# Two-layer decoder with attention, inner dynamics, ternary FFN and routed experts

A Trainium2 kernel in raw Bass, and a series of changes to it. Each change is traced through the code, then its result is given.

The kernel holds 1024 tokens as eight tiles of 128 partitions, in token-major buffers such as `X`, `R` and `A` and feature-major ones such as `XT`, `CT` and `LT`. Each stage (norm, projections, attention, inner steps, feed-forward, experts) is one `nc.Block` in which the tensor engine fills PSUM banks, the scalar and vector engines empty them, and the pool engine takes powers, products and copies in SBUF. Inside a block, counted semaphores order the engines, and many engines end by waiting for their own last writes. `stage_block` clears and frees the semaphores of the stage before when the next one opens. The first inputs arrive in `load_inputs` through the sync and scalar queues, and the first `small_attention` waits for the loads listed in `later`.

## The inputs

The reference program's inputs, by name, type and shape:

~~~text
x: float32 [16, 64, 128]
ctx_1024: float32 [16, 64, 128]
L0_attn_qkv_w: float32 [128, 384]
L0_attn_qkv_b: float32 [384]
L0_attn_out_w: float32 [128, 128]
L0_attn_out_b: float32 [128]
L0_attn_g_attn: float32 [128]
L0_attn_b_attn: float32 [128]
L0_attn_g1: float32 [128]
L0_attn_b1: float32 [128]
L0_attn_g2: float32 [128]
L0_attn_b2: float32 [128]
L0_attn_w_ctx: float32 [128, 128]
L0_attn_w_x: float32 [128, 128]
L0_attn_b_inl: float32 [128]
L0_attn_ff_w1: float32 [128, 512]
L0_attn_ff_b1: float32 [512]
L0_attn_ff_w2: float32 [512, 128]
L0_attn_ff_b2: float32 [128]
L0_xattn_Wq: float32 [128, 128]
L0_xattn_Wkv: float32 [128, 16]
L0_xattn_Wo: float32 [128, 128]
L0_ffn_w1: float32 [512, 128]
L0_ffn_conv_w: float32 [512, 1, 3]
L0_ffn_conv_b: float32 [512]
L0_ffn_w2: float32 [128, 512]
L1_attn_w_qkv: float32 [16, 3, 128, 64]
L1_attn_w_o: float32 [1024, 128]
L1_xattn_w_q: float32 [128, 128]
L1_xattn_w_k: float32 [128, 128]
L1_xattn_w_v: float32 [128, 128]
L1_xattn_w_o: float32 [128, 128]
L1_ffn_wq: float32 [128, 128]
L1_ffn_wk: float32 [128, 128]
L1_ffn_wv: float32 [128, 128]
L1_ffn_wo: float32 [128, 128]
L1_ffn_w_router: float32 [128, 8]
L1_ffn_wg: float32 [8, 128, 384]
L1_ffn_wu: float32 [8, 128, 384]
L1_ffn_wd: float32 [8, 384, 128]
L1_ffn_g1: float32 [128]
L1_ffn_g2: float32 [128]
~~~

## The kernel

This version passes the check below. Parts that the changes do not touch are left out, as marked.

~~~python
from contextlib import ExitStack, contextmanager
import numpy as np
import concourse.bass as bass
from concourse import mybir
F32 = mybir.dt.float32
BF16 = mybir.dt.bfloat16
F32R = mybir.dt.float32r
U32 = mybir.dt.uint32
ALU = mybir.AluOpType
ACT = mybir.ActivationFunctionType
AX = mybir.AxisListType.X
P = 128
B, S, D = 16, 64, 128
NTOK = B * S
NT = NTOK // P
HALF = NTOK // 2
TH = NT // 2
H, HD = 16, 8
FF = 512
NC = FF // P
NP1, N1 = 8, 64
NE, HID = 8, 384
HC = HID // P
NPAR = 14 + 2 * NC
ROUND = 1.5 * 2.0**23
MASKED = -1e30
class Chip:
    def __init__(self, nc, stack):
        self.nc, self.stack, self.buf = nc, stack, {}
        self.current, self.past, self.stage = [], [], 0
    def sb(self, name, shape, dt=F32):
        self.buf[name] = self.stack.enter_context(self.nc.sbuf_tensor(name, [P, *shape], dt))
        return self.buf[name]
    def __getitem__(self, name):
        return self.buf[name]
def stage_semaphores(nc, ch, *names):
    sems = [nc.alloc_semaphore(f"{n}_{ch.stage}") for n in names]
    ch.current += sems
    return sems
@contextmanager
def stage_block(nc, ch):
    if ch.past:
        nc.clear_and_free_semaphores(ch.past)
    with nc.Block() as block:
        yield block
    ch.past, ch.current = ch.current, []
    ch.stage += 1
def tile_cols(t, n=P):
    return bass.ds(t * n, n)
def load_inputs(nc, ch, ins, cst):
    def line(v):
        return v.rearrange("(a n) -> a n", a=1)
    def row(v):
# ... lines 54 to 56 left out
        (ch["X"][:, :, :], ins["x"].rearrange("(t b) s d -> (b s) t d", b=2)),
        (ch["identf"][:, :], cst["identf"]),
        (ch["wqkv0"][:, :], ins["L0_attn_qkv_w"]),
        (ch["causalf"][:, :], cst["causal"]), (ch["head_of"][:, :], cst["head_of"]),
        (ch["rows"][:, 0, :], row(ins["L0_attn_qkv_b"][2 * D:3 * D])),
    ]
    for n, name in enumerate(["L0_attn_g_attn", "L0_attn_b_attn", "L0_attn_g1", "L0_attn_b1", "L0_attn_g2",
                              "L0_attn_b2", "L0_attn_b_inl", "L0_attn_out_b", "L1_ffn_g1", "L1_ffn_g2"]):
        first.append((prow[n:n + 1, :], line(ins[name])))
    for n in range(4):
        for b in range(2):
            first.append((prow[10 + n:11 + n, 64 * b:64 * b + 64], line(ins["L0_attn_qkv_b"][64 * n:64 * n + 64])))
    first.append((prow[14:14 + NC, :], ins["L0_attn_ff_b1"].rearrange("(c p) -> c p", p=P)))
    first.append((prow[14 + NC:NPAR, :], ins["L0_ffn_conv_b"].rearrange("(c p) -> c p", p=P)))
    later = [
        (ch["wo0"][:, :], ins["L0_attn_out_w"]),
        (ch["rows"][:, 1, :], row(ins["L0_attn_out_b"])),
        (ch["wctx"][:, :], ins["L0_attn_w_ctx"]), (ch["wx"][:, :], ins["L0_attn_w_x"]),
        (ch["ffw1"][:, :], ins["L0_attn_ff_w1"]),
        (ch["ffw2"][:, :, :], ins["L0_attn_ff_w2"].rearrange("(c p) d -> p c d", p=P)),
        (ch["rows"][:, 2, :], row(ins["L0_attn_ff_b2"])),
# ... lines 78 to 86 left out
        (ch["ywo"][:, 2, :], ins["L1_xattn_w_v"]), (ch["ywo"][:, 3, :], ins["L1_xattn_w_o"]),
        (ch["mwq"][:, :], ins["L1_ffn_wq"]), (ch["mwk"][:, :], ins["L1_ffn_wk"]),
        (ch["mwv"][:, :], ins["L1_ffn_wv"]), (ch["mwo"][:, :], ins["L1_ffn_wo"]),
        (ch["wrout"][:, :], ins["L1_ffn_w_router"]),
    ]
    for e in range(2):
        for n, name in enumerate(("L1_ffn_wg", "L1_ffn_wu")):
            later.append((ch["We"][:, e, n * HID:(n + 1) * HID], ins[name][e]))
        later.append((ch["Wd"][:, e, :, :], ins["L1_ffn_wd"][e].rearrange("(c p) d -> p c d", p=P)))
    ch.arriving, ch.all_arrived = nc.alloc_semaphore("arriving"), 16 * len(later)
    with ExitStack() as st:
        loaded, small_done, ones_set, turned, kept = stage_semaphores(
            nc, ch, "loaded", "small_done", "ones_set", "turned", "kept")
        psum = ch["psum"]
        block = st.enter_context(stage_block(nc, ch))
        all_loaded = 16 * len(first)
        @block.sync
        def _(sp):
            for dst, src in first[0::2]:
                sp.dma_start(dst, src).then_inc(loaded, 16)
            for dst, src in later:
                sp.dma_start(dst, src).then_inc(ch.arriving, 16)
        @block.gpsimd
        def _(pool):
            pool.memset(ch["minus_half"][:, :], -0.5).then_inc(small_done, 1)
            pool.memset(ch["Qd"][:, :, :, :], 0.0).then_inc(small_done, 1)
            pool.memset(ch["Vd"][:, :, :, :, :], 0.0).then_inc(small_done, 1)
            pool.wait_ge(loaded, all_loaded)
            pool.tensor_copy(ch["identb"][:, :], ch["identf"][:, :]).then_inc(small_done, 1)
            pool.tensor_copy(ch["causal"][:, :], ch["causalf"][:, :]).then_inc(small_done, 1)
            pool.wait_ge(small_done, 5)
        @block.scalar
        def _(act):
            for dst, src in first[1::2]:
                act.dma_start(dst, src).then_inc(loaded, 16)
            act.wait_ge(turned, 1)
            act.activation(ch["params"][:, :], psum[:, 6, 0:NPAR], ACT.Copy).then_inc(kept, 1)
            act.wait_ge(kept, 1)
        @block.vector
        def _(dve):
            dve.memset(ch["ones"][:, :], 1.0).then_inc(ones_set, 1)
            dve.wait_ge(ones_set, 1)
        @block.tensor
        def _(pe):
            pe.wait_ge(loaded, all_loaded)
            pe.transpose(psum[:, 6, 0:NPAR], prow[0:NPAR, :], ch["identf"][0:NPAR, 0:NPAR]).then_inc(turned, 1)
def norm(nc, ch, src, dst, featT=None, gain=None, shift=None, eps=1e-5, rms=False, out=None):
    psum, par = ch["psum"], ch["params"]
    mv, rstd, var = ch["mv"], ch["rstd"], ch["var"]
    with ExitStack() as st:
        stats_done, agg_done, var_done, root_done, normed, turned, stored = stage_semaphores(
            nc, ch, "stats_done", "agg_done", "var_done", "root_done", "normed", "turned", "stored")
        block = st.enter_context(stage_block(nc, ch))
        @block.vector
        def _(dve):
            for t in range(NT):
                dve.bn_stats(ch["stats"][:, t, :], src[:, t, :]).then_inc(stats_done, 1)
            for t in range(NT):
                dve.wait_ge(stats_done, t + 1)
                dve.bn_aggr(mv[:, t, :], ch["stats"][:, t, :]).then_inc(agg_done, 1)
            dve.wait_ge(agg_done, NT)
            if rms:
                dve.tensor_tensor(var[:, :], mv[:, :, 0], mv[:, :, 0], ALU.mult).then_inc(var_done, 1)
                dve.wait_ge(var_done, 1)
                dve.scalar_tensor_tensor(out=var[:, :], in0=var[:, :], scalar=eps, in1=mv[:, :, 1], op0=ALU.add,
                                         op1=ALU.add).then_inc(var_done, 1)
            else:
                dve.tensor_scalar(var[:, :], mv[:, :, 1], eps, None, ALU.add).then_inc(var_done, 2)
            dve.wait_ge(root_done, 1)
            for t in range(NT):
                if rms:
                    dve.tensor_scalar(dst[:, t, :], src[:, t, :], rstd[:, t:t + 1], None, ALU.mult).then_inc(normed, 1)
                else:
                    dve.tensor_scalar(dst[:, t, :], src[:, t, :], mv[:, t, 0:1], rstd[:, t:t + 1], ALU.subtract,
                                      ALU.mult).then_inc(normed, 1)
            dve.wait_ge(normed, NT)
        @block.gpsimd
        def _(pool):
            pool.wait_ge(var_done, 2)
            pool.tensor_tensor(rstd[:, :], var[:, :], ch["minus_half"][:, :], ALU.pow).then_inc(root_done, 1)
        if featT is not None:
            @block.tensor
            def _(pe):
                for half in range(2):
                    for i in range(TH):
                        t = half * TH + i
                        pe.wait_ge(normed, t + 1)
                        mm = pe.transpose(psum[:, half, i * P:(i + 1) * P], dst[:, t, :], ch["identf"][:, :])
                    mm.then_inc(turned, 1)
            @block.scalar
            def _(act):
                for half in range(2):
                    act.wait_ge(turned, half + 1)
                    cols = featT[:, half * HALF:(half + 1) * HALF]
                    scale = par[:, gain:gain + 1] if gain is not None else 1.0
                    bias = par[:, shift:shift + 1] if shift is not None else 0.0
                    act.activation(cols, psum[:, half, :], ACT.Identity, scale=scale, bias=bias).then_inc(stored, 1)
                act.wait_ge(stored, 2)
        if out is not None:
            @block.sync
            def _(sp):
                rows = out.rearrange("(t b) s d -> (b s) t d", b=2)
                for half in range(2):
                    sp.wait_ge(normed, TH * (half + 1))
                    sp.dma_start(rows[:, half * TH:(half + 1) * TH, :], dst[:, half * TH:(half + 1) * TH, :])\
                        .then_inc(stored, 16)
                sp.wait_ge(stored, 32)
def small_qkv(nc, ch, wq, wk, wv, srcq, srckv, bias=False, rotated=None):
    psum, par = ch["psum"], ch["params"]
    QK = (ch["QP"], ch["KP"])
    def packed(src, b):
        return src[:, :].rearrange("p (t b s) -> p b t s", b=2, s=S)[:, b]
    with ExitStack() as st:
        qk_done, qk_kept, v_done, v_kept, rot_done, rot_kept, mixed, mixed_k = stage_semaphores(
            nc, ch, "qk_done", "qk_kept", "v_done", "v_kept", "rot_done", "rot_kept", "mixed", "mixed_k")
        block = st.enter_context(stage_block(nc, ch))
# ... lines 203 to 213 left out
        def _(pe):
            four(pe, (wq, wk), qk_done)
            for half in range(2):
                for i in range(TH):
                    mm = pe.matmul(psum[:, 4 + half, i * P:(i + 1) * P], srckv[:, tile_cols(half * TH + i)], wv,
                                   start=True, stop=True)
                mm.then_inc(v_done, 1)
            if rotated is not None:
                four(pe, rotated, rot_done, qk_kept)
        @block.scalar
        def _(act):
            for n in range(4):
                act.wait_ge(qk_done, n + 1)
                act.activation(QK[n // 2][:, n % 2, :], psum[:, n, :], ACT.Identity,
                               bias=par[:, 10 + n:11 + n] if bias else 0.0).then_inc(qk_kept, 1)
            if rotated is not None:
                for n in range(4):
                    act.wait_ge(rot_done, n + 1)
                    act.activation(ch["rot"][:, n, :], psum[:, n, :], ACT.Copy).then_inc(rot_kept, 1)
                act.wait_ge(rot_kept, 4)
            act.wait_ge(qk_kept, 4)
        @block.vector
        def _(dve):
            for half in range(2):
                dve.wait_ge(v_done, half + 1)
                v = ch["V"][:, half * TH:(half + 1) * TH, :]
                p = psum[:, 4 + half, :].rearrange("p (t d) -> p t d", d=D)
                if bias:
                    dve.tensor_tensor(v, p, ch["rows"][:, 0, :].unsqueeze(1).to_broadcast([P, TH, D]), ALU.add)\
                        .then_inc(v_kept, 1)
                else:
                    dve.tensor_copy(v, p).then_inc(v_kept, 1)
            if rotated is not None:
                for n in range(4):
                    x = QK[n // 2][:, n % 2, :].rearrange("p (t s) -> p t s", s=S)
                    r = ch["rot"][:, n, :].rearrange("p (t s) -> p t s", s=S)
                    dve.wait_ge(qk_kept, n + 1)
                    dve.tensor_tensor(x, x, ch["cos"][:, :].unsqueeze(1).to_broadcast([P, NT, S]), ALU.mult)\
                        .then_inc(mixed, 1)
                    dve.wait_ge(mixed_k, n + 1)
                    dve.wait_ge(mixed, 2 * n + 1)
                    dve.tensor_tensor(x, x, r, ALU.add).then_inc(mixed, 1)
                dve.wait_ge(mixed, 8)
            dve.wait_ge(v_kept, 2)
        if rotated is not None:
            @block.gpsimd
            def _(pool):
                for n in range(4):
                    r = ch["rot"][:, n, :].rearrange("p (t s) -> p t s", s=S)
                    pool.wait_ge(rot_kept, n + 1)
                    pool.tensor_tensor(r, r, ch["sin"][:, :].unsqueeze(1).to_broadcast([P, NT, S]), ALU.mult)\
                        .then_inc(mixed_k, 1)
def small_attention(nc, ch, causal=False, zero_keys=0, arrivals=False):
    psum = ch["psum"]
    scale = float(HD) ** -0.5
    Qd, Kx, Vd, Pr, Pn, PT, mx, den, rden = (ch[n] for n in ("Qd", "Kx", "Vd", "Pr", "Pn", "PT", "mx", "den", "rden"))
    pad, AT = ch["pad"], ch["AT"]
    with ExitStack() as st:
        (keys_spread, query_placed, scores_done, max_done, pad_max, centred, exp_done, pad_done, sum_done, sum_pad,
         inverse_done, probs_done, turned, turned_kept, values_placed, pv_done, out_kept) = stage_semaphores(
            nc, ch, "keys_spread", "query_placed", "scores_done", "max_done", "pad_max", "centred", "exp_done",
            "pad_done", "sum_done", "sum_pad", "inverse_done", "probs_done", "turned", "turned_kept",
            "values_placed", "pv_done", "out_kept")
        block = st.enter_context(stage_block(nc, ch))
        def rounds(eng, before, step):
            before()
            step(0, 0)
            with eng.Fori(0, NT // 2 - 2) as i:
                step(2 * i + 1, 1)
                step(2 * i + 2, 0)
            for t in range(NT - 3, NT):
                step(t, t % 2)
        def has(t, ahead):
            return not isinstance(t, int) or 0 <= t + ahead < NT
        if arrivals:
            @block.sync
            def _(sp):
                sp.wait_ge(ch.arriving, ch.all_arrived)
        @block.gpsimd
        def _(pool):
            def spread_keys(t, s):
                pool.wait_ge(scores_done, t + 1)
                k = ch["KP"][:, :, tile_cols(t, S)]
                pool.tensor_tensor(Kx[:, s, :, :, :], k.unsqueeze(2).to_broadcast([P, 2, 8, S]),
                                   ch["head_of"][:, :].unsqueeze(1).unsqueeze(3).to_broadcast([P, 2, 8, S]),
                                   ALU.mult).then_inc(keys_spread, 1)
            def normalise(t, s):
                pool.wait_ge(inverse_done, t + 1)
                pool.wait_ge(turned, t + 1)
                pool.tensor_tensor(Pn[:, s, :, :], Pr[:, s, :, :],
                                   rden[:, s, :].unsqueeze(2).to_broadcast([P, H, S]), ALU.mult)\
                    .then_inc(probs_done, 1)
            def before():
                pool.sem_inc(probs_done, 2)
                spread_keys(0, 0)
                spread_keys(1, 1)
                spread_keys(2, 0)
            def step(t, s):
                normalise(t, s)
                if has(t, 3):
                    spread_keys(t + 3, 1 - s)
            rounds(pool, before, step)
        @block.scalar
        def _(act):
# ... lines 318 to 323 left out
            def place_values(t, s):
                act.wait_ge(pv_done, t + 1)
                for b in range(2):
                    for odd in range(2):
                        src = ch["V"][64 * b:64 * b + 64, bass.ds(t, 1), :].rearrange(
                            "p a (g m o d) -> p (a g) m o d", g=4, m=2, o=2)[:, :, :, odd, :]
                        dst = Vd[64 * odd:64 * odd + 64, s, b, :, :].rearrange("p g (a d) -> p g a d", d=HD)
                        act.activation(dst[:, :, odd:odd + 7:6, :], src, ACT.Copy).then_inc(values_placed, 1)
            def exponentials(t, s):
                act.wait_ge(centred, t + 3)
# ... lines 334 to 336 left out
            def keep_turned(t, s):
                act.wait_ge(turned, t + 3)
                act.wait_ge(pv_done, t + 1)
                for m in range(2):
                    act.activation(PT[:, s, 4 * m:4 * m + 4, :].rearrange("p h q -> p (h q)"), psum[:, 4 + m, :],
                                   ACT.Copy).then_inc(turned_kept, 1)
            def keep_out(t, s):
                act.wait_ge(pv_done, t + 3)
                act.activation(AT[:, tile_cols(t)], psum[:, 6 + s, 0:P], ACT.Copy).then_inc(out_kept, 1)
            def before():
                act.sem_inc(out_kept, 2)
# ... lines 348 to 403 left out
        def _(pe):
# ... lines 405 to 423 left out
            def values(t, s):
                pe.wait_ge(turned_kept, 2 * t + 4)
                pe.wait_ge(values_placed, 4 * t + 4)
                pe.wait_ge(out_kept, t + 1)
                for b in range(2):
                    for m in range(2):
                        for g in range(4):
                            mm = pe.matmul(psum[32 * g:32 * g + 32, 6 + s, 64 * b:64 * b + 64], Vd[:, s, b, g, 32 * m:32 * m + 32],
                                           PT[:, s, 2 * g + m, 64 * b:64 * b + 64], start=(m == 0), stop=(m == 1))
                mm.then_inc(pv_done, 1)
            def before():
                pe.sem_inc(scores_done, 2)
# ... lines 436 to 446 left out
            values(NT - 1, (NT - 1) % 2)
def project_add(nc, ch, wo, dst, adds, featT=None, feat_bias=None):
    psum, AT = ch["psum"], ch["AT"]
    with ExitStack() as st:
        proj_done, added, feat_done, feat_kept = stage_semaphores(nc, ch, "proj_done", "added", "feat_done",
                                                                  "feat_kept")
        block = st.enter_context(stage_block(nc, ch))
        @block.tensor
        def _(pe):
            for half in range(2):
                for i in range(TH):
                    mm = pe.matmul(psum[:, half, i * P:(i + 1) * P], AT[:, tile_cols(half * TH + i)], wo,
                                   start=True, stop=True)
                mm.then_inc(proj_done, 1)
            if featT is not None:
                for half in range(2):
                    pe.matmul(psum[:, 2 + half, :], wo, AT[:, half * HALF:(half + 1) * HALF], start=True, stop=True)\
                        .then_inc(feat_done, 1)
        @block.vector
        def _(dve):
            n = 0
            for half in range(2):
                dve.wait_ge(proj_done, half + 1)
                cols = slice(half * TH, (half + 1) * TH)
                cur = psum[:, half, :].rearrange("p (t d) -> p t d", d=D)
                for a in adds:
                    if n and cur is not None and n % len(adds):
                        dve.wait_ge(added, n)
                    term = a[:, cols, :] if len(a.shape) == 3 else a.unsqueeze(1).to_broadcast([P, TH, D])
                    dve.tensor_tensor(dst[:, cols, :], cur, term, ALU.add).then_inc(added, 1)
                    cur = dst[:, cols, :]
                    n += 1
            dve.wait_ge(added, n)
        if featT is not None:
            @block.scalar
            def _(act):
                for half in range(2):
                    act.wait_ge(feat_done, half + 1)
                    act.activation(featT[:, half * HALF:(half + 1) * HALF], psum[:, 2 + half, :], ACT.Identity,
                                   bias=ch["params"][:, feat_bias:feat_bias + 1]).then_inc(feat_kept, 1)
                act.wait_ge(feat_kept, 2)
def inner_steps(nc, ch, steps=8, dt=0.1):
    psum, xs, ctx = ch["psum"], ch["XT"], ch["LT"]
    with ExitStack() as st:
        w, u, drift, slowed, pulled = (st.enter_context(nc.sbuf_tensor(n, [P, 2, HALF], F32))
                                       for n in ("w", "u", "drift", "slowed", "pulled"))
        pre_done, tanh_done, speed_done, state_done, parts_done, drift_done = (
            stage_semaphores(nc, ch, f"{n}0", f"{n}1") for n in
            ("pre_done", "tanh_done", "speed_done", "state_done", "parts_done", "drift_done"))
        (cleared,) = stage_semaphores(nc, ch, "cleared")
        block = st.enter_context(stage_block(nc, ch))
        def half_of(a, h):
            return a[:, h * HALF:(h + 1) * HALF]
        @block.tensor
        def _(pe):
            with pe.Fori(0, steps) as i:
                for h in range(2):
                    pe.wait_ge(tanh_done[h], i + 1)
                    pe.matmul(psum[:, h, :], ch["wctx"][:, :], half_of(ctx, h), start=True, stop=False)
                    pe.wait_ge(state_done[h], i + 1)
                    pe.matmul(psum[:, h, :], ch["wx"][:, :], half_of(xs, h), start=False, stop=True)\
                        .then_inc(pre_done[h], 1)
        @block.scalar
        def _(act):
            def parts(h, i):
                act.wait_ge(state_done[h], i + 1)
                act.wait_ge(drift_done[h], i + 1)
                act.activation(slowed[:, h, :], w[:, h, :], ACT.Copy, scale=1.0 - dt).then_inc(parts_done[h], 1)
                act.activation(pulled[:, h, :], half_of(xs, h), ACT.Copy, scale=dt * dt).then_inc(parts_done[h], 1)
            def squash(h, i):
                act.wait_ge(pre_done[h], i + 1)
                act.wait_ge(speed_done[h], i + 1)
                act.activation(u[:, h, :], psum[:, h, :], ACT.Tanh, bias=ch["params"][:, 6:7])\
                    .then_inc(tanh_done[h], 1)
            for h in range(2):
                act.sem_inc(tanh_done[h], 1)
            act.wait_ge(cleared, 1)
            parts(0, 0)
            with act.Fori(0, steps) as i:
                squash(0, i)
                parts(1, i)
                squash(1, i)
                parts(0, i + 1)
        @block.gpsimd
        def _(pool):
            def drifts(h, i):
                pool.wait_ge(parts_done[h], 2 * i + 2)
                pool.wait_ge(speed_done[h], i + 1)
                pool.tensor_tensor(drift[:, h, :], slowed[:, h, :], pulled[:, h, :], ALU.subtract)\
                    .then_inc(drift_done[h], 1)
            pool.memset(w[:, :, :], 0.0).then_inc(cleared, 1)
            for h in range(2):
                pool.sem_inc(drift_done[h], 1)
            drifts(0, 0)
            with pool.Fori(0, steps) as i:
                drifts(1, i)
                drifts(0, i + 1)
        @block.vector
        def _(dve):
            for h in range(2):
                dve.sem_inc(speed_done[h], 1)
                dve.sem_inc(state_done[h], 1)
            with dve.Fori(0, steps) as i:
                for h in range(2):
                    dve.wait_ge(tanh_done[h], i + 2)
                    dve.wait_ge(drift_done[h], i + 2)
                    dve.scalar_tensor_tensor(out=w[:, h, :], in0=u[:, h, :], scalar=dt * dt, in1=drift[:, h, :],
                                             op0=ALU.mult, op1=ALU.add).then_inc(speed_done[h], 1)
                    dve.wait_ge(speed_done[h], i + 2)
                    dve.tensor_tensor(half_of(xs, h), half_of(xs, h), w[:, h, :], ALU.add)\
                        .then_inc(state_done[h], 1)
def turn_add(nc, ch, featT, dst, add):
    psum = ch["psum"]
    with ExitStack() as st:
        turned, added = stage_semaphores(nc, ch, "turned", "added")
        block = st.enter_context(stage_block(nc, ch))
        @block.tensor
        def _(pe):
            for half in range(2):
                for i in range(TH):
                    mm = pe.transpose(psum[:, half, i * P:(i + 1) * P], featT[:, tile_cols(half * TH + i)],
                                      ch["identf"][:, :])
                mm.then_inc(turned, 1)
        @block.vector
        def _(dve):
            for half in range(2):
                dve.wait_ge(turned, half + 1)
                cols = slice(half * TH, (half + 1) * TH)
                dve.tensor_tensor(dst[:, cols, :], psum[:, half, :].rearrange("p (t d) -> p t d", d=D),
                                  add[:, cols, :], ALU.add).then_inc(added, 1)
            dve.wait_ge(added, 2)
def gelu_mlp(nc, ch, x0, x2, dst):
    psum, XT = ch["psum"], ch["XT"]
    with ExitStack() as st:
        hidden = st.enter_context(nc.sbuf_tensor("hidden", [P, NC, NTOK], F32))
        up_done, gelu_done, down_done, rest_done, added = stage_semaphores(
            nc, ch, "up_done", "gelu_done", "down_done", "rest_done", "added")
        absum_done, total_done, scaled, ternary, ctx_turned, ctx_kept, yw_turned, ternary_turned, ready, prepared, w_high = \
            stage_semaphores(nc, ch, "absum_done", "total_done", "scaled", "ternary", "ctx_turned", "ctx_kept",
                             "yw_turned", "ternary_turned", "ready", "prepared", "w_high")
        block = st.enter_context(stage_block(nc, ch))
        @block.tensor
        def _(pe):
            def up(half):
                for c in range(NC):
                    if half:
                        pe.wait_ge(gelu_done, c + 1)
                    pe.matmul(psum[:, c, :], ch["ffw1"][:, c * P:(c + 1) * P], XT[:, half * HALF:(half + 1) * HALF],
                              start=True, stop=True).then_inc(up_done, 1)
# ... lines 596 to 603 left out
            for half in range(2):
                for i in range(TH):
                    mm = pe.transpose(psum[:, 6 + half, i * P:(i + 1) * P], ch["C"][:, half * TH + i, :],
                                      ch["identf"][:, :])
                mm.then_inc(ctx_turned, 1)
            pe.wait_ge(absum_done, 2)
            pe.matmul(psum[:, 5, 0:2], ch["ones"][:, :], ch["absum"][:, :], start=True, stop=True).then_inc(total_done, 1)
            up(1)
            pe.wait_ge(ctx_kept, 1)
            for i in range(4):
                mm = pe.transpose(psum[:, 6, i * P:(i + 1) * P], ch["ywo"][:, i, :], ch["identf"][:, :])
            mm.then_inc(yw_turned, 1)
            down(0)
            pe.wait_ge(ternary, 2)
            pe.wait_ge(ctx_kept, 2)
            for m in range(2):
                for c in range(NC):
                    at = m * FF // 2 + c * 64
                    mm = pe.transpose(psum[:, 7, at:at + 64].bitcast(BF16), ch["wtern"][:, m, c * P:(c + 1) * P],
                                      ch["identb"][:, :])
            mm.then_inc(ternary_turned, 1)
            pe.wait_ge(scaled, 1)
            down(1)
        @block.scalar
        def _(act):
            def gelu(half):
                for c in range(NC):
                    act.wait_ge(up_done, half * NC + c + 1)
                    act.activation(hidden[:, c, half * HALF:(half + 1) * HALF], psum[:, c, :], ACT.Gelu,
                                   bias=ch["params"][:, 14 + c:15 + c]).then_inc(gelu_done, 1)
            gelu(0)
            for half in range(2):
                act.wait_ge(ctx_turned, half + 1)
                act.activation(ch["CT"][:, half * HALF:(half + 1) * HALF], psum[:, 6 + half, :], ACT.Copy)\
                    .then_inc(ctx_kept, 1)
            gelu(1)
            act.wait_ge(yw_turned, 1)
            act.activation(ch["yw"][:, :], psum[:, 6, :], ACT.Copy).then_inc(ready, 1)
            act.wait_ge(ternary_turned, 1)
            act.activation(ch["wternT"][:, :, :].rearrange("p m f -> p (m f)"), psum[:, 7, :].bitcast(BF16), ACT.Copy)\
                .then_inc(ready, 1)
            act.wait_ge(ready, 2)
        @block.vector
        def _(dve):
            w1, w2 = ch["bw1"][:, :, :].rearrange("p c d -> p (c d)"), ch["bw2"][:, :]
            for m, w in enumerate((w1, w2)):
                dve.tensor_reduce(ch["absum"][:, m:m + 1], w, AX, ALU.add, apply_absolute_value=True)\
                    .then_inc(absum_done, 1)
            dve.tensor_tensor(dst[:, :, :], x0[:, :, :], x2[:, :, :], ALU.add).then_inc(rest_done, 1)
            dve.wait_ge(rest_done, 1)
            dve.tensor_tensor(dst[:, :, :], dst[:, :, :], ch["rows"][:, 2, :].unsqueeze(1).to_broadcast([P, NT, D]),
                              ALU.add).then_inc(rest_done, 1)
            dve.wait_ge(total_done, 1)
            dve.tensor_scalar(ch["wmean"][:, :], psum[:, 5, 0:2], 1.0 / (FF * D), 1e-5, ALU.mult, ALU.max)\
                .then_inc(scaled, 1)
            dve.wait_ge(scaled, 1)
            dve.reciprocal(ch["winv"][:, :], ch["wmean"][:, :]).then_inc(scaled, 1)
            dve.wait_ge(scaled, 2)
            for m, w in enumerate((w1, w2)):
                dve.tensor_scalar(w, w, ch["winv"][:, m:m + 1], ROUND, ALU.mult, ALU.add).then_inc(scaled, 1)
                dve.wait_ge(scaled, 3 + 2 * m)
                dve.tensor_scalar(w, w, -ROUND, 1.0, ALU.add, ALU.min).then_inc(scaled, 1)
                dve.wait_ge(scaled, 4 + 2 * m)
                dve.tensor_scalar(ch["wtern"][:, m, :], w, -1.0, None, ALU.max).then_inc(ternary, 1)
            dve.wait_ge(rest_done, 2)
            for half in range(2):
                dve.wait_ge(down_done, half + 1)
                cols = slice(half * TH, (half + 1) * TH)
                dve.tensor_tensor(dst[:, cols, :], psum[:, 4 + half, :].rearrange("p (t d) -> p t d", d=D),
                                  dst[:, cols, :], ALU.add).then_inc(added, 1)
            dve.wait_ge(added, 2)
        @block.gpsimd
        def _(pool):
            for m in range(2):
                pool.tensor_copy(ch["xwkr"][:, m, :].rearrange("p (h d) -> p h d", d=HD),
                                 ch["xwkv"][:, m * HD:(m + 1) * HD].unsqueeze(1).to_broadcast([P, H, HD]))\
                    .then_inc(prepared, 1)
            for m, w in enumerate(("mwq", "mwk")):
                src = ch[w][:, :].rearrange("p (h r d) -> p h r d", r=2, d=HD // 2)
                turned = ch["mrot"][:, m, :].rearrange("p (h r d) -> p h r d", r=2, d=HD // 2)
                pool.tensor_scalar(turned[:, :, 0, :], src[:, :, 1, :], -1.0, None, ALU.mult).then_inc(prepared, 1)
                pool.tensor_copy(turned[:, :, 1, :], src[:, :, 0, :]).then_inc(prepared, 1)
            for e in range(2):
                pool.tensor_copy(ch["WH"][:, e, :], ch["We"][:, e, :]).then_inc(w_high, 1)
                pool.wait_ge(w_high, e + 1)
                pool.tensor_tensor(ch["WL"][:, e, :], ch["We"][:, e, :], ch["WH"][:, e, :].bitcast(F32), ALU.subtract)\
                    .then_inc(prepared, 1)
            pool.wait_ge(prepared, 8)
def quantize(dve, chain, at, dst, src, tmp, scale, clipped=True):
    dve.tensor_scalar(tmp, src, scale, ROUND, ALU.mult, ALU.add).then_inc(chain, 1)
    dve.wait_ge(chain, at + 1)
    dve.tensor_scalar(tmp, tmp, ROUND + 127.0, ROUND - 128.0, ALU.min, ALU.max).then_inc(chain, 1)
    dve.wait_ge(chain, at + 2)
    return dve.tensor_scalar(dst, tmp, -ROUND, None, ALU.add)
def quantized_ffn(nc, ch, x, dst):
    psum, identf, identb = ch["psum"], ch["identf"], ch["identb"]
    wT = ch["wternT"]
    w1T, w2T = wT[:, 0, :], wT[:, 1, :].rearrange("p (c d) -> p c d", d=D)
    with ExitStack() as st:
        def sb(n, shape, dt=F32):
            return st.enter_context(nc.sbuf_tensor(n, [P, *shape], dt))
# ... lines 705 to 710 left out
        (chain, x_quantized, x_turned, x_kept, rows_done, rows_kept, hid_done, grid_done, centre_done, conv_done,
         silu_done, h_turned, h_quantized, hq_turned, hq_kept, down_done, added) = stage_semaphores(
            nc, ch, "chain", "x_quantized", "x_turned", "x_kept", "rows_done", "rows_kept", "hid_done", "grid_done",
            "centre_done", "conv_done", "silu_done", "h_turned", "h_quantized", "hq_turned", "hq_kept", "down_done",
            "added")
        block = st.enter_context(stage_block(nc, ch))
        UNITS = 2 * NC
        def seqs(a, c, half):
            return a[:, c, half * HALF:(half + 1) * HALF].rearrange("p (b s) -> p b s", s=S)
        def add_tile(dve, t):
            dve.wait_ge(down_done, t + 1)
            dve.scalar_tensor_tensor(out=dst[:, t, :], in0=psum[:, 6 + t % 2, 0:D], scalar=back[:, 1, t:t + 1],
                                     in1=x[:, t, :], op0=ALU.mult, op1=ALU.add).then_inc(added, 1)
        @block.vector
        def _(dve):
# ... lines 726 to 847 left out
def wide_attention(nc, ch, w_qkv, w_o, dst):
    psum, XT = ch["psum"], ch["XT"]
    Pr, PT, mx, den, rden = (ch[n] for n in ("Pr", "PT", "mx", "den", "rden"))
    with ExitStack() as st:
        def sb(n, shape):
            return st.enter_context(nc.sbuf_tensor(n, [P, *shape], F32))
# ... lines 854 to 872 left out
        def _(sp):
            def load(j, s):
                sp.wait_ge(v_done, 2 * j + 2)
                for par in range(2):
                    h = 2 * j + par
                    sp.dma_start(W[:, s, :, par, :], w_qkv[bass.ds(h, 1)].rearrange("h a v n -> v (h a) n"))\
                        .then_inc(loaded[s], 16)
                sp.wait_ge(out_done, j + 1)
                sp.dma_start(Wo[:, s, :], w_o[bass.ds(j * P, P), :]).then_inc(loaded_out[s], 16)
            load(0, 0)
            load(1, 1)
            with sp.Fori(1, NP1 // 2) as i:
                load(2 * i, 0)
                load(2 * i + 1, 1)
# ... lines 887 to 1002 left out
        def _(pool):
            def step(j, i, s, one, two):
                pool.wait_ge(inverse_done, j + 1)
                pool.tensor_tensor(Pr[:, s, :, :], Pr[:, s, :, :], rden[:, s, :].unsqueeze(2).to_broadcast([P, 16, S]),
                                   ALU.mult).then_inc(probs_done, 1)
            pairs(pool, lambda: None, step)
# ... lines 1009 to 1049 left out
def experts(nc, ch, wg, wu, wd, dst):
    psum, XT, comb = ch["psum"], ch["XT"], ch["comb"]
    W, Wd, WH, WL = ch["We"], ch["Wd"], ch["WH"], ch["WL"]
    with ExitStack() as st:
        def sb(n, shape, dt=F32):
            return st.enter_context(nc.sbuf_tensor(f"{n}_{ch.stage}", [P, *shape], dt))
        XH, XL = sb("XH", [NTOK], F32R), sb("XL", [NTOK], F32R)
# ... lines 1057 to 1075 left out
        def _(sp):
            def load(e, s):
                for n, w in enumerate((wg, wu)):
                    sp.dma_start(W[:, s, n * HID:(n + 1) * HID].unsqueeze(1),
                                 w[bass.ds(e, 1)].rearrange("e d n -> d e n")).then_inc(loaded[s], 16)
                sp.dma_start(Wd[:, s, :, :], wd[bass.ds(e, 1)].rearrange("e (c p) d -> p (e c) d", p=P))\
                    .then_inc(loaded[s], 16)
            with sp.Fori(1, NE // 2) as i:
                for s in range(2):
                    sp.wait_ge(down_done, 4 * i + 2 * s)
                    load(2 * i + s, s)
        @block.gpsimd
        def _(pool):
            def split(i, s):
                pool.wait_ge(loaded[s], 48 * i)
                pool.tensor_tensor(WH[:, s, :], W[:, s, :], ch["ones"][:, 0:1].to_broadcast([P, 2 * HID]), ALU.mult).then_inc(w_high, 1)
                pool.wait_ge(w_high, 2 * i + s + 1)
                pool.tensor_tensor(WL[:, s, :], W[:, s, :], WH[:, s, :].bitcast(F32), ALU.subtract).then_inc(w_low, 1)
            pool.sem_inc(w_high, 2)
            pool.sem_inc(w_low, 2)
            with pool.Fori(1, NE // 2) as i:
                split(i, 0)
                split(i, 1)
# ... lines 1099 to 1133 left out
        def _(act):
            def gate(u, k):
                for c in range(HC):
                    act.wait_ge(gate_done, 3 * u + c + 1)
                    act.wait_ge(prod_done, 3 * u + c + 1)
                    act.activation(sg[:, c, :], psum[:, c, :], ACT.Silu).then_inc(silu_done, 1)
            for half in range(2):
                cols = slice(half * HALF, (half + 1) * HALF)
                act.activation(XH[:, cols], XT[:, cols], ACT.Copy).then_inc(x_high, 1)
            act.wait_ge(chain, 2)
            act.activation(prob[:, :, :], prob[:, :, :], ACT.Exp).then_inc(exp_done, 1)
            act.sem_inc(silu_done, 3)
            gate(0, 0)
            units(act, lambda u, i, k, ahead: gate(u + 1, (k + 1) % 4) if ahead else None)
# ... lines 1148 to 1205 left out
def decoder(nc, ins, cst, out):
    with ExitStack() as stack:
        ch = Chip(nc, stack)
        ch.buf["psum"] = stack.enter_context(nc.psum_tensor("psum", [P, 8, 512], F32))
# ... lines 1210 to 1258 left out
        ch.sb("ywo", [4, D])
        ch.sb("yw", [4 * D])
        ch.sb("mrot", [2, D])
        ch.sb("wrout", [NE])
        ch.sb("comb", [NT, NE])
        ch.sb("rows", [3, D])
        ch.sb("prow", [P])
        ch.sb("params", [NPAR])
        X, R, A, XT, CT, LT = (ch[n] for n in ("X", "R", "A", "XT", "CT", "LT"))
        load_inputs(nc, ch, ins, cst)
        w = ch["wqkv0"]
        norm(nc, ch, X, R, XT, gain=0, shift=1)
        small_qkv(nc, ch, w[:, 0:D], w[:, D:2 * D], w[:, 2 * D:3 * D], XT, XT, bias=True)
        small_attention(nc, ch, causal=True, arrivals=True)
        project_add(nc, ch, ch["wo0"][:, :], A, [X, ch["rows"][:, 1, :]], featT=LT, feat_bias=7)
        norm(nc, ch, A, R, XT, gain=2, shift=3)
        inner_steps(nc, ch)
        turn_add(nc, ch, XT, A, A)
        norm(nc, ch, A, R, XT, gain=4, shift=5)
        gelu_mlp(nc, ch, X, A, R)
        norm(nc, ch, R, X, XT)
        small_qkv(nc, ch, ch["xwq"][:, :], ch["xwkr"][:, 0, :], ch["xwkr"][:, 1, :], XT, CT)
        small_attention(nc, ch, zero_keys=2 * S)
# ... lines 1282 to 1292 left out
        norm(nc, ch, X, R, XT, gain=8, eps=1e-6, rms=True)
        small_qkv(nc, ch, ch["mwq"][:, :], ch["mwk"][:, :], ch["mwv"][:, :], XT, XT,
                  rotated=(ch["mrot"][:, 0, :], ch["mrot"][:, 1, :]))
        small_attention(nc, ch, causal=True)
        project_add(nc, ch, ch["mwo"][:, :], R, [X])
        norm(nc, ch, R, A, XT, gain=9, eps=1e-6, rms=True)
        experts(nc, ch, ins["L1_ffn_wg"], ins["L1_ffn_wu"], ins["L1_ffn_wd"], R)
        sum_rows(nc, ch, R, X)
        norm(nc, ch, R, X, out=out)
        nc.clear_and_free_semaphores(ch.past + [ch.arriving])
def sum_rows(nc, ch, dst, add):
    with ExitStack() as st:
        (added,) = stage_semaphores(nc, ch, "added")
        block = st.enter_context(stage_block(nc, ch))
        @block.vector
        def _(dve):
            dve.tensor_tensor(dst[:, :, :], dst[:, :, :], add[:, :, :], ALU.add).then_inc(added, 1)
            dve.wait_ge(added, 1)
def constants():
# ... lines 1312 to 1315 left out
    return {
# ... lines 1317 to 1319 left out
        "iota8": np.tile(np.arange(NE, dtype=np.float32), (P, 1)),
# ... lines 1321 to 1323 left out
def kernel(**inputs):
# ... lines 1325 to 1330 left out
    for group, given in ((ins, inputs), (cst, constants())):
        for name, a in given.items():
            a = _np.ascontiguousarray(a)
            arrays[f"in_{name}_dram"] = a
            group[name] = nc.dram_tensor(f"in_{name}_dram", a.shape, _mybir.dt.from_np(a.dtype),
                                         kind="ExternalInput").ap()
    out = nc.dram_tensor("out_0_dram", (B, S, D), F32, kind="ExternalOutput").ap()
# ... lines 1338 to 1341 left out
~~~

## The check

Each version is built for the chip and then run in the instruction-level simulator with its race detector on. The run must end, and the outputs must be finite and agree with the reference within bounds. A version can fail by a data race (a PSUM bank conflict among them), a semaphore race, a deadlock, NaN or inf, wrong values, a read of memory that it has not written, or a refusal by the build. The simulator fills memory that was never written with NaN and refuses most reads of bytes that still belong to an earlier tile.

## Change 1, to the kernel above

This one passes the check and is taken as given; a later change starts from it.

~~~diff
--- before.py
+++ after.py
@@ -27,14 +27,15 @@
 class Chip:
     def __init__(self, nc, stack):
         self.nc, self.stack, self.buf = nc, stack, {}
-        self.current, self.past, self.stage = [], [], 0
+        self.current, self.past, self.stage, self.parts, self.block = [], [], 0, 0, None
     def sb(self, name, shape, dt=F32):
         self.buf[name] = self.stack.enter_context(self.nc.sbuf_tensor(name, [P, *shape], dt))
         return self.buf[name]
     def __getitem__(self, name):
         return self.buf[name]
 def stage_semaphores(nc, ch, *names):
-    sems = [nc.alloc_semaphore(f"{n}_{ch.stage}") for n in names]
+    sems = [nc.alloc_semaphore(f"{n}_{ch.stage}_{ch.parts}") for n in names]
+    ch.parts += 1
     ch.current += sems
     return sems
 @contextmanager
~~~

## Change 2, on top of change 1

~~~diff
--- before.py
+++ after.py
@@ -64,9 +64,8 @@
     for n, name in enumerate(["L0_attn_g_attn", "L0_attn_b_attn", "L0_attn_g1", "L0_attn_b1", "L0_attn_g2",
                               "L0_attn_b2", "L0_attn_b_inl", "L0_attn_out_b", "L1_ffn_g1", "L1_ffn_g2"]):
         first.append((prow[n:n + 1, :], line(ins[name])))
-    for n in range(4):
-        for b in range(2):
-            first.append((prow[10 + n:11 + n, 64 * b:64 * b + 64], line(ins["L0_attn_qkv_b"][64 * n:64 * n + 64])))
+    first.append((prow[10:14, :].rearrange("n (b d) -> n b d", b=2),
+                  ins["L0_attn_qkv_b"][0:2 * D].rearrange("(n a d) -> n a d", a=1, d=64).to_broadcast([4, 2, 64])))
     first.append((prow[14:14 + NC, :], ins["L0_attn_ff_b1"].rearrange("(c p) -> c p", p=P)))
     first.append((prow[14 + NC:NPAR, :], ins["L0_ffn_conv_b"].rearrange("(c p) -> c p", p=P)))
     later = [
@@ -94,7 +93,6 @@
         for n, name in enumerate(("L1_ffn_wg", "L1_ffn_wu")):
             later.append((ch["We"][:, e, n * HID:(n + 1) * HID], ins[name][e]))
         later.append((ch["Wd"][:, e, :, :], ins["L1_ffn_wd"][e].rearrange("(c p) d -> p c d", p=P)))
-    ch.arriving, ch.all_arrived = nc.alloc_semaphore("arriving"), 16 * len(later)
     with ExitStack() as st:
         loaded, small_done, ones_set, turned, kept = stage_semaphores(
             nc, ch, "loaded", "small_done", "ones_set", "turned", "kept")
@@ -105,8 +103,6 @@
         def _(sp):
             for dst, src in first[0::2]:
                 sp.dma_start(dst, src).then_inc(loaded, 16)
-            for dst, src in later:
-                sp.dma_start(dst, src).then_inc(ch.arriving, 16)
         @block.gpsimd
         def _(pool):
             pool.memset(ch["minus_half"][:, :], -0.5).then_inc(small_done, 1)
@@ -131,6 +127,7 @@
         def _(pe):
             pe.wait_ge(loaded, all_loaded)
             pe.transpose(psum[:, 6, 0:NPAR], prow[0:NPAR, :], ch["identf"][0:NPAR, 0:NPAR]).then_inc(turned, 1)
+    return later
 def norm(nc, ch, src, dst, featT=None, gain=None, shift=None, eps=1e-5, rms=False, out=None):
     psum, par = ch["psum"], ch["params"]
     mv, rstd, var = ch["mv"], ch["rstd"], ch["var"]
@@ -264,17 +261,17 @@
                     pool.wait_ge(rot_kept, n + 1)
                     pool.tensor_tensor(r, r, ch["sin"][:, :].unsqueeze(1).to_broadcast([P, NT, S]), ALU.mult)\
                         .then_inc(mixed_k, 1)
-def small_attention(nc, ch, causal=False, zero_keys=0, arrivals=False):
+def small_attention(nc, ch, causal=False, zero_keys=0, loads=()):
     psum = ch["psum"]
     scale = float(HD) ** -0.5
     Qd, Kx, Vd, Pr, Pn, PT, mx, den, rden = (ch[n] for n in ("Qd", "Kx", "Vd", "Pr", "Pn", "PT", "mx", "den", "rden"))
     pad, AT = ch["pad"], ch["AT"]
     with ExitStack() as st:
         (keys_spread, query_placed, scores_done, max_done, pad_max, centred, exp_done, pad_done, sum_done, sum_pad,
-         inverse_done, probs_done, turned, turned_kept, values_placed, pv_done, out_kept) = stage_semaphores(
+         inverse_done, probs_done, turned, turned_kept, values_placed, pv_done, out_kept, arrived) = stage_semaphores(
             nc, ch, "keys_spread", "query_placed", "scores_done", "max_done", "pad_max", "centred", "exp_done",
             "pad_done", "sum_done", "sum_pad", "inverse_done", "probs_done", "turned", "turned_kept",
-            "values_placed", "pv_done", "out_kept")
+            "values_placed", "pv_done", "out_kept", "arrived")
         block = st.enter_context(stage_block(nc, ch))
         def rounds(eng, before, step):
             before()
@@ -286,10 +283,12 @@
                 step(t, t % 2)
         def has(t, ahead):
             return not isinstance(t, int) or 0 <= t + ahead < NT
-        if arrivals:
+        if loads:
             @block.sync
             def _(sp):
-                sp.wait_ge(ch.arriving, ch.all_arrived)
+                for dst, src in loads:
+                    sp.dma_start(dst, src).then_inc(arrived, 16)
+                sp.wait_ge(arrived, 16 * len(loads))
         @block.gpsimd
         def _(pool):
             def spread_keys(t, s):
@@ -1266,11 +1265,11 @@
         ch.sb("prow", [P])
         ch.sb("params", [NPAR])
         X, R, A, XT, CT, LT = (ch[n] for n in ("X", "R", "A", "XT", "CT", "LT"))
-        load_inputs(nc, ch, ins, cst)
+        later_loads = load_inputs(nc, ch, ins, cst)
         w = ch["wqkv0"]
         norm(nc, ch, X, R, XT, gain=0, shift=1)
         small_qkv(nc, ch, w[:, 0:D], w[:, D:2 * D], w[:, 2 * D:3 * D], XT, XT, bias=True)
-        small_attention(nc, ch, causal=True, arrivals=True)
+        small_attention(nc, ch, causal=True, loads=later_loads)
         project_add(nc, ch, ch["wo0"][:, :], A, [X, ch["rows"][:, 1, :]], featT=LT, feat_bias=7)
         norm(nc, ch, A, R, XT, gain=2, shift=3)
         inner_steps(nc, ch)
@@ -1300,7 +1299,7 @@
         experts(nc, ch, ins["L1_ffn_wg"], ins["L1_ffn_wu"], ins["L1_ffn_wd"], R)
         sum_rows(nc, ch, R, X)
         norm(nc, ch, R, X, out=out)
-        nc.clear_and_free_semaphores(ch.past + [ch.arriving])
+        nc.clear_and_free_semaphores(ch.past)
 def sum_rows(nc, ch, dst, add):
     with ExitStack() as st:
         (added,) = stage_semaphores(nc, ch, "added")
~~~

The change merges the eight query and key bias loads into one broadcast DMA, and issues the later loads inside the first small_attention, counted on arrived instead of ch.arriving. Two things are to be checked: whether no buffer in later is read before that small_attention has ended, and whether the merged DMA puts each 64-value bias group in both halves of its prow row.

In the version it starts from, the sync engine issues the `later` loads in the first block, and `sp.wait_ge(ch.arriving, ch.all_arrived)` awaits them in the first `small_attention`. They could be in flight from `load_inputs` to the end of that attention. Now both issue and wait lie inside that attention, a span within the old one, so no access newly falls beside a load. The `norm` and `small_qkv` ahead of it take `params`, `wqkv0` and `rows[:, 0, :]`, all fed by `first`. Each load adds 16 and `sp.wait_ge(arrived, 16 * len(loads))` asks for the whole sum; the Trainium skill's page on DMA says that only the full count means landed data. `project_add` reads `wo0` one block later.

The merged destination is [4, 2, 64]: row 10 + n, column 64b + d. The source gives value 64n + d with step 0 over b, so both halves receive group n, as the eight loads wrote. The same page allows a repeating source, and each destination element is named once. `all_loaded` is `16 * len(first)`, so it shrinks with the seven removed DMAs.

Verdict: it passes the check.

Result: the version passed the check.

## Change 3, on top of change 2

~~~diff
--- before.py
+++ after.py
@@ -27,15 +27,14 @@
 class Chip:
     def __init__(self, nc, stack):
         self.nc, self.stack, self.buf = nc, stack, {}
-        self.current, self.past, self.stage, self.parts, self.block = [], [], 0, 0, None
+        self.current, self.past, self.stage = [], [], 0
     def sb(self, name, shape, dt=F32):
         self.buf[name] = self.stack.enter_context(self.nc.sbuf_tensor(name, [P, *shape], dt))
         return self.buf[name]
     def __getitem__(self, name):
         return self.buf[name]
 def stage_semaphores(nc, ch, *names):
-    sems = [nc.alloc_semaphore(f"{n}_{ch.stage}_{ch.parts}") for n in names]
-    ch.parts += 1
+    sems = [nc.alloc_semaphore(f"{n}_{ch.stage}") for n in names]
     ch.current += sems
     return sems
 @contextmanager
@@ -160,8 +159,11 @@
             dve.wait_ge(normed, NT)
         @block.gpsimd
         def _(pool):
-            pool.wait_ge(var_done, 2)
-            pool.tensor_tensor(rstd[:, :], var[:, :], ch["minus_half"][:, :], ALU.pow).then_inc(root_done, 1)
+            for half in range(2):
+                cols = slice(half * TH, (half + 1) * TH)
+                pool.wait_ge(var_done, 2 * half + 2)
+                pool.tensor_tensor(rstd[:, cols], var[:, cols], ch["minus_half"][:, cols], ALU.pow)\
+                    .then_inc(root_done, 1)
         if featT is not None:
             @block.tensor
             def _(pe):
@@ -169,7 +171,7 @@
                     for i in range(TH):
                         t = half * TH + i
                         pe.wait_ge(normed, t + 1)
-                        mm = pe.transpose(psum[:, half, i * P:(i + 1) * P], dst[:, t, :], ch["identf"][:, :])
+                        mm = pe.transpose(psum[:, 6 + half, i * P:(i + 1) * P], dst[:, t, :], ch["identf"][:, :])
                     mm.then_inc(turned, 1)
             @block.scalar
             def _(act):
~~~

The change drops ch.parts from semaphore names, splits norm's power step on the pool engine into two halves, and moves norm's transposes to PSUM banks 6 and 7. Two things are to be checked: whether var_done reaches every value that the pool loop waits for, and whether the scalar engine's activation into featT reads the banks that the transposes write.

`NT` is 8 and `TH` is 4. Without `rms`, the only increment is `dve.tensor_scalar(var[:, :], mv[:, :, 1], eps, None, ALU.add).then_inc(var_done, 2)`; with it, two increments of 1. Either way `var_done` ends at 2. The pool loop waits for 2, writes columns 0 to 3 of `rstd`, raises `root_done` to 1, and then waits for a 4 that never comes.

`dve.wait_ge(root_done, 1)` passes on that first half, and the vector loop takes `rstd[:, t:t + 1]` for t from 0 to 7. In the first `norm`, t = 4 reads column 4, which no instruction has written.

The activation still reads `psum[:, half, :]`, banks 0 and 1, while the transposes now write banks 6 and 7. That second fault is met later: it needs `turned` at 1, hence the completed step t = 3 and its transpose, while step t = 4 stands right behind t = 3 on the vector queue with no wait between. The unwritten half of `rstd` is read first.

Verdict: it reads memory that it has not written, or goes out of bounds.

Result: the version read memory that it had not written, or went out of bounds.

~~~text
RuntimeError: Attempt to read data for sbuf tensor rstd (id: 29) accessed memory that's uninitialized
~~~

## Change 4, to the kernel above

~~~diff
--- before.py
+++ after.py
@@ -581,9 +581,9 @@
         hidden = st.enter_context(nc.sbuf_tensor("hidden", [P, NC, NTOK], F32))
         up_done, gelu_done, down_done, rest_done, added = stage_semaphores(
             nc, ch, "up_done", "gelu_done", "down_done", "rest_done", "added")
-        absum_done, total_done, scaled, ternary, ctx_turned, ctx_kept, yw_turned, ternary_turned, ready, prepared, w_high = \
+        absum_done, total_done, scaled, ternary, ctx_turned, ctx_kept, yw_turned, ternary_turned, ready, w_high = \
             stage_semaphores(nc, ch, "absum_done", "total_done", "scaled", "ternary", "ctx_turned", "ctx_kept",
-                             "yw_turned", "ternary_turned", "ready", "prepared", "w_high")
+                             "yw_turned", "ternary_turned", "ready", "w_high")
         block = st.enter_context(stage_block(nc, ch))
         @block.tensor
         def _(pe):
@@ -677,18 +677,18 @@
             for m in range(2):
                 pool.tensor_copy(ch["xwkr"][:, m, :].rearrange("p (h d) -> p h d", d=HD),
                                  ch["xwkv"][:, m * HD:(m + 1) * HD].unsqueeze(1).to_broadcast([P, H, HD]))\
-                    .then_inc(prepared, 1)
+                    .then_inc(ready, 1)
             for m, w in enumerate(("mwq", "mwk")):
                 src = ch[w][:, :].rearrange("p (h r d) -> p h r d", r=2, d=HD // 2)
                 turned = ch["mrot"][:, m, :].rearrange("p (h r d) -> p h r d", r=2, d=HD // 2)
-                pool.tensor_scalar(turned[:, :, 0, :], src[:, :, 1, :], -1.0, None, ALU.mult).then_inc(prepared, 1)
-                pool.tensor_copy(turned[:, :, 1, :], src[:, :, 0, :]).then_inc(prepared, 1)
+                pool.tensor_scalar(turned[:, :, 0, :], src[:, :, 1, :], -1.0, None, ALU.mult).then_inc(ready, 1)
+                pool.tensor_copy(turned[:, :, 1, :], src[:, :, 0, :]).then_inc(ready, 1)
             for e in range(2):
                 pool.tensor_copy(ch["WH"][:, e, :], ch["We"][:, e, :]).then_inc(w_high, 1)
                 pool.wait_ge(w_high, e + 1)
                 pool.tensor_tensor(ch["WL"][:, e, :], ch["We"][:, e, :], ch["WH"][:, e, :].bitcast(F32), ALU.subtract)\
-                    .then_inc(prepared, 1)
-            pool.wait_ge(prepared, 8)
+                    .then_inc(ready, 1)
+            pool.wait_ge(ready, 10)
 def quantize(dve, chain, at, dst, src, tmp, scale, clipped=True):
     dve.tensor_scalar(tmp, src, scale, ROUND, ALU.mult, ALU.add).then_inc(chain, 1)
     dve.wait_ge(chain, at + 1)
~~~

The change removes the semaphore prepared from gelu_mlp, lets the pool engine's eight increments go to ready, and has that engine wait for ten. Two things are to be checked: whether the scalar engine's wait for two on the shared ready guards nothing that needs its own two writes complete, and whether the increments of ready by both engines total exactly ten.

The scalar engine ends its block with two activations, into `ch["yw"]` and `ch["wternT"]`, each with `.then_inc(ready, 1)`, and then `act.wait_ge(ready, 2)`. The pool engine starts its block with two copies into `ch["xwkr"]`, which now also add 1 each to `ready` and have no wait ahead of them. The scalar writes stand behind `yw_turned` and `ternary_turned`, late in the tensor engine's work. So `ready` can reach 2 through the two pool copies while neither scalar write has completed, or the scalar writes can be among the increments that meet it. The wait does not tell the two apart, and that is a semaphore race.

The pool increments are 2 for `xwkr`, 4 for `mrot` and 2 for `WL`, eight in all. With the scalar engine's two, the total is ten, so `pool.wait_ge(ready, 10)` can be met and covers every write counted on `ready`. Blocks join the engines, as `wo0` shows by being awaited on sync and read on the tensor engine, so the pool engine's wait still keeps the next block behind both scalar writes; the scalar engine's own wait is ambiguous all the same, and that fails the check.

Verdict: it fails with a semaphore race.

Result: the version failed with a semaphore race.

~~~text
SemaphoreRace: Activation (I-1459) waits for semaphore $125 ready_9 >= 2, which can be met by Pool (I-1445) (incremented it to 1), Pool (I-1446) (incremented it to 2) and also by Activation (I-1411) (incremented it to 9), Activation (I-1413) (incremented it to 10): on hardware the wait may pass after either.
~~~
